# A change to a kernel

A Trainium2 kernel in raw Bass. Each change is traced through the code before it is run; then its result is given, and at the end why.

## The inputs

From the reference program:

~~~python
kernel_name = 'mk_seq_postln_d1_jaxref_r8_bd0da1'
_drawn_inputs = setup_inputs
def setup_inputs(seed: int=0):
    np.random.seed(seed)
    _w = jnp.asarray
    def _L0_attn_setup():
        import jax, jax.numpy as jnp
        import numpy as np
        B, T, D, H = (4, 256, 128, 16)
        HD = D // H
        EPS = 1e-05
        NEG = 10000000000.0
        key = jax.random.key(seed)
        k1, k2, k3 = jax.random.split(key, 3)
        return {'target': jax.random.normal(k1, (B, T, D), dtype=jnp.float32), 'w_qkv': jax.random.normal(k2, (D, 3 * D), dtype=jnp.float32) * 0.02, 'w_proj': jax.random.normal(k3, (D, D), dtype=jnp.float32) * (0.02 / np.sqrt(24.0)), 'b_proj': jnp.zeros((D,), dtype=jnp.float32), 'ln_gamma': jnp.ones((D,), dtype=jnp.float32), 'ln_beta': jnp.zeros((D,), dtype=jnp.float32)}
    _L0_attn_in = _L0_attn_setup()
    def _L0_ffn_setup():
        import jax, jax.numpy as jnp
        import numpy as np
        B, S, D, E, F = (2, 128, 128, 14, 256)
        key = jax.random.key(seed)
        k0, k1, k2, k3 = jax.random.split(key, 4)
        h = jax.random.normal(k0, (B, S, D), jnp.float32)
        gate_w = jax.random.normal(k1, (E, D), jnp.float32) * 0.02
        w1 = jax.random.normal(k2, (E, D, F), jnp.float32) * (1.0 / np.sqrt(D).astype(np.float32))
        b1 = jnp.zeros((E, F), jnp.float32)
        w2 = jax.random.normal(k3, (E, F, D), jnp.float32) * (1.0 / np.sqrt(F).astype(np.float32))
        b2 = jnp.zeros((E, D), jnp.float32)
        return {'h': h, 'gate_w': gate_w, 'w1': w1, 'b1': b1, 'w2': w2, 'b2': b2}
    _L0_ffn_in = _L0_ffn_setup()
    _d = {'L0_attn_target': _L0_attn_in['target'], 'L0_attn_w_qkv': _L0_attn_in['w_qkv'], 'L0_attn_w_proj': _L0_attn_in['w_proj'], 'L0_attn_b_proj': _L0_attn_in['b_proj'], 'L0_attn_ln_gamma': _L0_attn_in['ln_gamma'], 'L0_attn_ln_beta': _L0_attn_in['ln_beta'], 'L0_ffn_gate_w': _L0_ffn_in['gate_w'], 'L0_ffn_w1': _L0_ffn_in['w1'], 'L0_ffn_b1': _L0_ffn_in['b1'], 'L0_ffn_w2': _L0_ffn_in['w2'], 'L0_ffn_b2': _L0_ffn_in['b2']}
    _x0 = _d['L0_attn_target']
    _d['L0_attn_target'] = jax.random.normal(jax.random.fold_in(jax.random.key(seed), 1), (16, 256, 128), dtype=_x0.dtype)
    del _x0
    return _d
def setup_inputs(seed=0):
    import zlib
    import numpy as np
    out = dict(_drawn_inputs(seed))
    spreads = {'L0_attn_b_proj': (0.0, 0.1),
     'L0_attn_ln_gamma': (1.0, 0.2),
     'L0_attn_ln_beta': (0.0, 0.1),
     'L0_ffn_b1': (0.0, 0.349),
     'L0_ffn_b2': (0.0, 0.1)}
    factors = {'L0_attn_w_qkv': 8.0, 'L0_attn_w_proj': 8.0}
    for name, (base, spread) in spreads.items():
        noise = np.random.default_rng([zlib.crc32(name.encode()), seed]).standard_normal(out[name].shape)
        drawn = base * np.exp(spread * noise) if base else spread * noise
        out[name] = jnp.asarray(drawn.astype(out[name].dtype))
    for name, factor in factors.items():
        out[name] = (out[name] * factor).astype(out[name].dtype)
    return out
~~~

## The kernel

This version passes the check below. Parts that the changes do not touch are left out, as marked.

~~~python
from contextlib import ExitStack
import concourse.bass as bass
from concourse import mybir
F32 = mybir.dt.float32
BF16 = mybir.dt.bfloat16
U32 = mybir.dt.uint32
I32 = mybir.dt.int32
ALU = mybir.AluOpType
ACT = mybir.ActivationFunctionType
X = mybir.AxisListType.X
P = 128
H = 16
EPS = 1e-5
NEG = -1e30
def after(eng, sem, count):
    if not isinstance(count, int) or count > 0:
        eng.wait_ge(sem, count)
def transformer_layer(nc, x, w_qkv, w_proj, b_proj, ln_gamma, ln_beta, gate_w, w1, b1, w2, b2, out):
    B, T, D = x.shape
    E, _, F = w1.shape
    HD = D // H
    SCALE = float(HD) ** -0.5
    TT = T // P
    NT = B * TT
    FC = F // P
    NP = H // 2
    SHIFT = 96
    assert D == P and T == 2 * P and H * HD == P
    N = B * T
    REGION = N + P
    ROW = D + 1
    XR = 6
    TILES = -(-(2 * N // P + E - 1) // XR) * XR
    PADS = TT + 1
    EXPERT_BITS = 4
    BLOCK_BITS = 10
    assert E <= 1 << EXPERT_BITS and EXPERT_BITS * XR <= 24
    assert REGION % P == 0 and E * (REGION // P) < 1 << BLOCK_BITS and XR % 2 == 0
    def on(s):
        return not isinstance(s, int) or 0 <= s < B
    def early(t):
        return isinstance(t, int) and t < 4
    def is_tile(s):
        return not isinstance(s, int) or 0 <= s < TILES
    sorted_rows = nc.dram_tensor("sorted_rows", (E * REGION + P, ROW), F32, kind="Internal").ap()
    results = nc.dram_tensor("results", (2 * N, D), F32, kind="Internal").ap()
    x_tiles = x.rearrange("b (i p) d -> b p i d", p=P)
    out_chunks = out.rearrange("(c b) (i p) d -> c p (b i) d", b=2, p=P)
    with ExitStack() as ctx:
        def sb(name, shape, dt=F32):
            return ctx.enter_context(nc.sbuf_tensor(name, shape, dt))
        def ps(name, shape, dt=F32):
            return ctx.enter_context(nc.psum_tensor(name, shape, dt))
        def sem(name):
            return ctx.enter_context(nc.semaphore(name))
# ... lines 56 to 71 left out
        earlier = sb("earlier", [P, P], BF16)
        ones_bf = sb("ones_bf", [P, P], BF16)
        region_at = sb("region_at", [P, E])
        tile_no = sb("tile_no", [P, 1])
        tile_no_i = sb("tile_no_i", [P, 1], I32)
# ... lines 77 to 121 left out
        both = sb("both", [P, TT, E], BF16)
        seen = sb("seen", [P, E], BF16)
        row_of = sb("row_of", [P, TT, E])
# ... lines 125 to 145 left out
        CH = 2 * TT
        NCH = NT // CH
# ... lines 148 to 167 left out
        S = [ps(f"S{i}", [P, 1024]) for i in range(2)]
        M = [ps(f"M{i}", [P, 512]) for i in range(2)]
        O = ps("O", [P, 512])
        G = ps("G", [P, 512])
# ... lines 172 to 206 left out
        o_copied = sem("o_copied")
# ... lines 208 to 235 left out
        numbered = sem("numbered")
        iotas = sem("iotas")
        chosen_done = sem("chosen_done")
        both_done = sem("both_done")
        seen_done = sem("seen_done")
        rank_ready = sem("rank_ready")
        rank_read = sem("rank_read")
# ... lines 243 to 280 left out
        FIRST, LAST = 5, 5 + (B - 5) // 3 * 3
        def run(eng, body):
            for t in range(FIRST):
                body(t, t % 3, t // 3)
            with eng.Fori(0, (LAST - FIRST) // 3) as i:
                for k in range(3):
                    body(i * 3 + (FIRST + k), (FIRST + k) % 3, i + (FIRST + k) // 3)
            for t in range(LAST, B + 5):
                body(t, t % 3, t // 3)
        def run_tiles(eng, body):
            for s in range(XR):
                body(s, s % XR, s // XR)
            with eng.Fori(0, TILES // XR - 1) as i:
                for k in range(XR):
                    body(i * XR + (XR + k), k, i + 1)
            for s in range(TILES, TILES + 3):
                body(s, s % XR, s // XR)
        def x3(c, i):
            return x2_all[:, 2 * c + i // TT, (i % TT) * D:(i % TT) * D + D]
        def run_chunks(eng, *stages):
            def body(c, half):
                for lag, stage in stages:
                    if not isinstance(c, int) or 0 <= c - lag < NCH:
                        stage(c - lag, (half - lag) % 2)
            for c in range(4):
                body(c, c % 2)
            with eng.Fori(0, NCH // 2 - 2) as i:
                for half in range(2):
                    body(i * 2 + (4 + half), half)
            for c in range(NCH, NCH + 4):
                body(c, c % 2)
        M_UNITS = []
        for p in range(NP):
            M_UNITS.append((1, 2 * p, 2))
            if p % 2:
                M_UNITS.append((0, 2 * p - 2, 4))
        NM = len(M_UNITS)
        def s_unit(t, u):
            return (t - 2, u - 2) if u >= 2 else (t - 3, u + NP - 2)
        def pv_quad(t, u):
            return {1: (t - 3, 2), 3: (t - 3, 3), 5: (t - 2, 0), 7: (t - 2, 1)}.get(u)
        def wait_apart(eng, sem, count, *more):
            if not isinstance(count, int):
                count = eng.to_reg(count)
            elif count <= 0:
                return
            eng.wait_ge(weights_in, 96)
            for s in (sem, *more):
                eng.wait_ge(s, count)
        def zeroed(stack):
            return stack.rearrange("p h q -> p (h q)").bitcast(U32)
        def experts_of(eng, turn):
            return eng.value_load(expert_word[0:1, bass.ds(turn, 1)], min_val=0, max_val=(1 << EXPERT_BITS * XR) - 1)
        def expert(word, q):
            return ((word >> EXPERT_BITS * q) & ((1 << EXPERT_BITS) - 1)).with_bounds(min_val=0, max_val=E - 1)
        block = ctx.enter_context(nc.Block())
        @block.sync
        def _(sp):
# ... lines 339 to 342 left out
            for to, row in ((bproj_all, b_proj), (gamma_all, ln_gamma), (beta_all, ln_beta)):
                sp.dma_start(to[:, :], row.rearrange("(o d) -> o d", o=1).broadcast_to([P, D])).then_inc(weights_in, 16)
            def load_experts(t):
                by_expert = experts[:, :].rearrange("p (e n) -> p e n", e=E)
                w2_parts = [(by_expert[:, :, AT_W2 + c * D:AT_W2 + c * D + D], w2[:, c * P:c * P + P].rearrange("e f d -> f e d"))
                            for c in range(FC)]
                b1_parts = [(by_expert[:, :, AT_B1 + c], b1[:, c * P:c * P + P].rearrange("e f -> f e")) for c in range(FC)]
                b2_part = (by_expert[:, :, AT_B2:AT_W2], b2.rearrange("(o e) d -> o e d", o=1).broadcast_to([P, E, D]))
                w1_part = (by_expert[:, :, 0:F], w1.rearrange("e d f -> d e f"))
                with nc.allow_non_contiguous_dma(reason="small"):
                    for to, part in {1: [w1_part], 2: w2_parts, 3: [b2_part, *b1_parts]}[t]:
                        sp.dma_start(to, part).then_inc(experts_in, 16)
            def body(t, r, lap):
                if on(t + 1):
                    after(sp, xT_ready, t - 1)
# ... lines 358 to 381 left out
                if isinstance(t, int) and t == B + 3:
                    sp.wait_ge(iotas, 6)
                    sp.dma_start(sorted_rows[bass.ds(E * REGION, P)], pad[:, 0]).then_inc(padded, 16)
                    sp.wait_ge(pad_rows_done, 1)
# ... lines 386 to 394 left out
            def load_rows(s, q, turn):
                if is_tile(s):
                    if q % 2 == 0:
                        blocks[0] = sp.value_load(block_word[0:1, bass.ds(turn * (XR // 2) + q // 2, 1)], min_val=0,
                                                  max_val=(1 << 2 * BLOCK_BITS) - 1)
                    n = (blocks[0] >> BLOCK_BITS * (q % 2)) & ((1 << BLOCK_BITS) - 1)
                    n = n.with_bounds(min_val=0, max_val=E * (REGION // P))
                    wait_apart(sp, rows_turned, s - XR + 1, ids_copied)
                    sp.dma_start(rows[:, q], sorted_rows[bass.ds(n * P, P)]).then_inc(rows_in[q], 16)
# ... lines 404 to 407 left out
            def load(c, half):
                wait_apart(sp, got_in[half], 16 * (c - half))
                for k in range(2):
                    sp.dma_start(got[k][:, bass.ts(c, CH)], by_chunk[c, k]).then_inc(got_in[half], 16)
            def store(c, half):
                wait_apart(sp, fin_done, c + 1)
                sp.dma_start(out_chunks[c], fin[:, half]).then_inc(out_sent[half], 16)
# ... lines 415 to 418 left out
        def _(pool):
# ... lines 420 to 430 left out
            def more_constants():
# ... lines 432 to 439 left out
                pool.memset(v_aug[:, :, :, :, HD:HD + 1], 1.0).then_inc(consts_p, 1)
                pool.memset(earlier[:, :], 1.0).then_inc(iotas, 1)
                pool.memset(pad[:, :, :], 0.0).then_inc(iotas, 1)
                pool.iota(place[:, :, :, :].rearrange("p b i k -> p (b i) k"), pattern=[[P, NT], [N, 2]], base=0,
                          channel_multiplier=1).then_inc(iotas, 1)
                pool.iota(tile_no_i[:, :], pattern=[[0, 1]], base=0, channel_multiplier=1).then_inc(iotas, 1)
                pool.wait_ge(iotas, 4)
                pool.affine_select(out=earlier[:, :], in_=earlier[:, :], compare_op=ALU.is_gt, fill=0.0, base=0,
                                   pattern=[[1, P]], channel_multiplier=-1).then_inc(iotas, 1)
                pool.memset(pad[:, :, D:ROW].bitcast(U32), 2 * N).then_inc(iotas, 1)
            pool.wait_ge(weights_in, 96)
            def body(t, r, lap):
                for u in range(NP):
                    s, n = s_unit(t, u)
# ... lines 454 to 463 left out
                    if u == 2 and on(t - 4):
# ... lines 465 to 467 left out
                        pool.wait_ge(yg_done, t - 3)
                        pool.tensor_tensor(ys[:, :, :], yg[:, :, :], x_beta[:, :, :], ALU.add).then_inc(ys_done, 1)
                    if u == (0 if early(t) else 3) and on(t):
                        after(pool, stacked[r], 16 * 12 * lap)
# ... lines 472 to 478 left out
                    if u == 5 and on(t - 3):
                        pool.wait_ge(xres_in[r], 16 * lap)
                        after(pool, y_ready, t - 3)
                        xr = xres[:, (r - 3) % 3]
                        pool.tensor_tensor(x_bproj[:, :, :], xr, bproj_all[:, None, :].broadcast_to([P, TT, D]),
                                           ALU.add).then_inc(residuals, 1)
                        after(pool, ys_done, t - 3)
                        pool.tensor_tensor(x_beta[:, :, :], xr, beta_all[:, None, :].broadcast_to([P, TT, D]),
                                           ALU.add).then_inc(residuals, 1)
                    if u in (2, 5, 6, 7) and on(t - 5):
                        n = (2, 5, 6, 7).index(u)
# ... lines 490 to 494 left out
                        pool.indirect_dma_start(sorted_rows, bass.IndirectOffsetOnAxis(
                            ap=row_no[:, q * 2 * TT + n:q * 2 * TT + n + 1], axis=0), x2[:, q, n % 2, n // 2], None).then_inc(scattered[q], 16)
            run(pool, body)
            def send(s, q, turn):
                if is_tile(s - 3):
                    q = (q - 3) % XR
                    wait_apart(pool, y_biased, s - 2)
                    pool.indirect_dma_start(results, bass.IndirectOffsetOnAxis(ap=y_rows[:, q, D:ROW].bitcast(U32), axis=0),
                                            y_rows[:, q, 0:D], None, bounds_check=2 * N - 1, oob_is_err=False).then_inc(sent[q], 16)
            run_tiles(pool, send)
            def add_up(c, half):
                pool.wait_ge(clipped_done, c + 1)
                residual = x2_all[:, bass.ts(c, 2), :].rearrange("p b (i d) -> p (b i) d", d=D)
                pool.tensor_tensor(residual, clipped[:, half], residual, ALU.add).then_inc(x3_done, 1)
            def invert(c, half):
                after(pool, fin_done, c - 1)
                pool.wait_ge(moe_var, c + 1)
                pool.tensor_tensor(rstd3[:, half], var_eps3[:, :], minus_half[:, :], ALU.pow).then_inc(moe_rstd, 1)
            run_chunks(pool, (1, add_up), (2, invert))
        @block.scalar
        def _(act):
            act.wait_ge(consts, 6)
            act.activation(warm[:, :], minus_half[:, 0:1], ACT.Exp).then_inc(warmed, 1)
            def body(t, r, lap):
                for u in range(NP):
                    s, n = s_unit(t, u)
# ... lines 521 to 563 left out
            def layers(s, q, turn):
                if is_tile(s):
                    act.wait_ge(rows_turned, s + 1)
                    after(act, h_ready, 2 * s - 2)
                    act.copy(rows_t[:, q % 2], (G, O)[q % 2][:, 0:P]).then_inc(rows_copied, 1)
                if is_tile(s - 1):
                    after(act, layer2_done, s - 2)
                    for f in range(FC):
                        act.wait_ge(h_ready, FC * (s - 1) + f + 1)
                        act.activation(hT[:, (q - 1) % 2, f], hidden[(q - 1) % 2 * FC + f], ACT.Gelu,
                                       bias=expert_now[:, (q - 1) % XR, AT_B1 + f:AT_B1 + f + 1]).then_inc(gelu_done, 1)
            run_tiles(act, layers)
            def weigh(c, half):
                act.wait_ge(got_in[half], 16 * (c - half) + 32)
                after(act, acc_done, c - 1)
                for i in range(CH):
                    last = act.activation(weighted[:, half, i], got[1][:, CH * c + i], ACT.Copy, scale=wgt[:, CH * c + i, 1:2])
                last.then_inc(weighted_done, 1)
            def finish(c, half):
                act.wait_ge(minus_mean_done, c + 1)
                after(act, out_sent[half], 8 * (c - half))
                for i in range(CH):
                    last = act.activation(fin[:, half, i], x3(c, i), ACT.Identity, bias=minus_mean[:, half, i:i + 1],
                                          scale=rstd3[:, half, i:i + 1])
                last.then_inc(fin_done, 1)
            run_chunks(act, (1, weigh), (3, finish))
        @block.vector
        def _(dve):
            dve.memset(zeroed(q_stack[:, 0]), 0).then_inc(queries_zeroed[0], 1)
            def more_constants():
                for i in (1, 2):
                    dve.memset(zeroed(q_stack[:, i]), 0).then_inc(queries_zeroed[i], 1)
                dve.memset(ones_bf[:, :], 1.0).then_inc(numbered, 1)
                dve.memset(ones_e[:, :], 1.0).then_inc(numbered, 1)
                dve.memset(seen[:, :], 0.0).then_inc(seen_done, 1)
                for e in range(E):
                    dve.memset(expert_no[:, e:e + 1], float(e)).then_inc(numbered, 1)
                    dve.memset(region_at[:, e:e + 1], float(e * REGION)).then_inc(numbered, 1)
                for q in range(XR):
                    dve.memset(expert_unit[:, q:q + 1], float(1 << EXPERT_BITS * q)).then_inc(numbered, 1)
                for q in range(2):
                    dve.memset(block_unit[:, q:q + 1], float(1 << BLOCK_BITS * q)).then_inc(numbered, 1)
                dve.wait_ge(iotas, 4)
                dve.tensor_copy(tile_no[:, :], tile_no_i[:, :]).then_inc(numbered, 1)
            dve.wait_ge(weights_in, 96)
            dve.tensor_copy(wqk[:, :, :].rearrange("p w (d h) -> p w d h", d=HD),
                            wqk_raw[:, 0:2 * D].rearrange("p (w h d) -> p w d h", w=2, h=H)).then_inc(consts_v, 1)
            dve.wait_ge(gate_turned, 1)
            dve.tensor_copy(gate_t[:, :], M[0][:, 0:E]).then_inc(consts_v, 1)
            def split(t, r):
                dve.wait_ge(h_split, t + 1)
                after(dve, l_split, t)
                dve.tensor_tensor(rest[:, :, :], G[:, :].rearrange("p (w q) -> p w q", w=2), part_h[:, r],
                                  ALU.subtract).then_inc(rest_left, 1)
                if isinstance(t, int) and t == 0:
                    more_constants()
            def body(t, r, lap):
                if on(t) and early(t):
                    split(t, r)
                for u in range(NP):
                    if u == 1 and on(t - 5):
                        dve.wait_ge(rank_ready, t - 4)
                        dve.tensor_tensor(row_of[:, :, :], O[:, 0:TT * E].rearrange("p (i e) -> p i e", i=TT),
                                          region_at[:, None, :].broadcast_to([P, TT, E]), ALU.add).then_inc(rank_read, 1)
                    if u < NM // 2 and on(t - 1):
                        for i in (2 * u, 2 * u + 1):
                            half, h0, nh = M_UNITS[i]
                            dve.wait_ge(m_ready, NM * (t - 1) + i + 1)
                            if i == 0:
                                after(dve, shift_made, t - 3)
                            dve.tensor_reduce(row_max[:, (r - 1) % 3, h0:h0 + nh, half],
                                              M[i % 2][:, :].rearrange("p (h k) -> p h k", h=nh), X, ALU.max).then_inc(m_reduced, 1)
                    if u == 1 and on(t - 5):
                        dve.tensor_tensor(seen[:, :], seen[:, :], both[:, 0], ALU.add).then_inc(row_done, 1)
                        dve.wait_ge(rank_read, t - 4)
                        for i in range(TT):
                            dve.tensor_tensor(row_chosen[:, 2 * i:2 * i + 2], chosen[:, i],
                                              row_of[:, i, None, :].broadcast_to([P, 2, E]), ALU.mult).then_inc(row_done, 1)
                        dve.wait_ge(row_done, (TT + 2) * (t - 5) + TT + 1)
                        dve.tensor_reduce(row_f[:, :], row_chosen[:, :, :], X, ALU.add).then_inc(row_done, 1)
                        dve.tensor_tensor(seen[:, :], seen[:, :], both[:, 1], ALU.add).then_inc(seen_done, 1)
                        wait_apart(dve, row_done, (TT + 2) * (t - 4))
                        q = (r - 5) % 3
                        dve.tensor_copy(row_no[:, q * 2 * TT:(q + 1) * 2 * TT], row_f[:, :]).then_inc(row_ready, 1)
                    if u == 1 and isinstance(t, int) and t == B + 3:
                        dve.wait_ge(counts_ready, 1)
                        dve.tensor_tensor(pad_row[:, :], G[:, 0:E], region_at[:, :], ALU.add).then_inc(pad_rows_done, 1)
                    if u == 0 and on(t - 5):
                        dve.wait_ge(top_kept, 2 * (t - 4))
                        for k in range(2):
                            dve.tensor_tensor(chosen[:, :, k], top_i_f[:, :, k, None].broadcast_to([P, TT, E]),
                                              expert_no[:, None, :].broadcast_to([P, TT, E]), ALU.is_equal).then_inc(chosen_done, 1)
                        dve.wait_ge(chosen_done, 2 * (t - 4))
                        dve.tensor_tensor(both[:, :, :], chosen[:, :, 0], chosen[:, :, 1], ALU.add).then_inc(both_done, 1)
                    if u == 0 and on(t - 4):
                        dve.wait_ge(y_ready, t - 3)
                        for i in range(TT):
                            dve.bn_stats(stats[:, i], y[:, i]).then_inc(stats_done, 1)
# ... lines 662 to 664 left out
                        dve.wait_ge(stats_done, 2 * TT * (t - 3))
                        dve.tensor_scalar(var_eps[:, :], moments[:, :, 1], EPS, None, ALU.add).then_inc(var_done, 1)
                    if u == 1 and on(t - 4):
                        dve.wait_ge(rstd_done, t - 3)
# ... lines 669 to 674 left out
                    if u == 3 and on(t - 4):
# ... lines 676 to 681 left out
                        dve.wait_ge(stats2_done, 2 * TT * (t - 3))
                        dve.tensor_scalar(var_eps2[:, :], moments2[:, :, 1], EPS, None, ALU.add).then_inc(var2_done, 1)
                    if u == 5 and on(t - 4):
                        dve.wait_ge(rstd2_done, t - 3)
# ... lines 686 to 693 left out
                    if u in (4, 5) and on(t - 3):
# ... lines 695 to 700 left out
                        dve.tensor_tensor(heads[:, i].rearrange("p (h d) -> p h d", h=H), turned[:, :, 0:HD],
                                          inv_sum[:, i, :, None].broadcast_to([P, H, HD]), ALU.mult).then_inc(o_normed, 1)
                    if u == 6 and on(t - 1):
                        dve.wait_ge(m_reduced, NM * t)
                        after(dve, shift_turned, t - 3)
                        b = (r - 1) % 3
                        dve.tensor_scalar(shift[:, b, 0], row_max[:, b], -1.0, None, ALU.mult).then_inc(shift_hi, 1)
                        dve.wait_ge(shift_hi, t)
                        dve.scalar_tensor_tensor(out=shift[:, b, 1], in0=row_max[:, b], scalar=-1.0, in1=shift[:, b, 0],
# ... lines 710 to 714 left out
                        for i in range(TT):
                            dve.max(top_v[:, i], logits[:, (r - 4) % 3, i]).then_inc(top_done, 1)
                        for i in range(TT):
                            wait_apart(dve, top_done, TT * (t - 4) + i + 1)
                            dve.max_index(top_i[:, i], top_v[:, i], logits[:, (r - 4) % 3, i]).then_inc(index_done, 1)
                        dve.wait_ge(index_done, TT * (t - 3))
                        dve.tensor_copy(top_v_all[:, t - 4], top_v[:, :, 0:2]).then_inc(top_kept, 1)
                        dve.tensor_copy(top_i_f[:, :, :], top_i[:, :, 0:2]).then_inc(top_kept, 1)
                    if u == 7 and on(t - 3):
                        dve.wait_ge(proj_ready, t - 2)
                        dve.wait_ge(residuals, 2 * (t - 3) + 1)
                        after(dve, yn_done, t - 3)
                        dve.tensor_tensor(y[:, :, :], G[:, 0:T].rearrange("p (i d) -> p i d", i=TT), x_bproj[:, :, :],
                                          ALU.add).then_inc(y_ready, 1)
            run(dve, body)
            dve.wait_ge(top_kept, 2 * B)
            tv = top_v_all[:, :, :, :].rearrange("p b i k -> p (b i) k")
            dve.tensor_tensor(diff[:, :], tv[:, :, 1], tv[:, :, 0], ALU.subtract).then_inc(diff_done, 1)
            dve.wait_ge(exp2_done, 1)
            dve.tensor_scalar(esum[:, :], exp2[:, :], 1.0, None, ALU.add).then_inc(wt, 1)
            dve.wait_ge(wt, 1)
            dve.reciprocal(wgt[:, :, 0], esum[:, :]).then_inc(wt, 1)
            dve.wait_ge(wt, 2)
            dve.tensor_tensor(wgt[:, :, 1], wgt[:, :, 0], exp2[:, :], ALU.mult).then_inc(wt, 1)
            dve.wait_ge(counts_ready, 2)
            dve.tensor_scalar(rounded[:, :], G[:, 0:E], float(P - 1), None, ALU.add).then_inc(table, 1)
            dve.wait_ge(table, 1)
            dve.tensor_scalar(tiles_i[:, :], rounded[:, :], P.bit_length() - 1, None, ALU.arith_shift_right).then_inc(table, 1)
            wait_apart(dve, table, 2)
            dve.tensor_copy(tiles[:, :], tiles_i[:, :]).then_inc(table, 1)
            dve.wait_ge(table, 3)
            dve.tensor_tensor_scan(tiles_end[:, :], ones_e[:, :], tiles[:, :], 0.0, ALU.mult, ALU.add).then_inc(table, 1)
            dve.tensor_scalar(skip[:, :], tiles[:, :], -1.0, float(REGION // P), ALU.mult, ALU.add).then_inc(table, 1)
            dve.wait_ge(table, 5)
            dve.tensor_scalar(ended[:, :], tiles_end[:, :], tile_no[:, 0:1], None, ALU.is_le).then_inc(table, 1)
            dve.wait_ge(table, 6)
            dve.tensor_tensor(skipped[:, :], ended[:, :], skip[:, :], ALU.mult).then_inc(table, 1)
            dve.tensor_reduce(n_ended[:, :], ended[:, :], X, ALU.add).then_inc(table, 1)
            dve.wait_ge(table, 8)
            dve.tensor_reduce(n_skipped[:, :], skipped[:, :], X, ALU.add).then_inc(table, 1)
            dve.tensor_scalar(tile_f[:, 0:1], n_ended[:, :], float(E - 1), None, ALU.min).then_inc(tile_f_done, 1)
            dve.wait_ge(table, 9)
            dve.tensor_tensor(tile_f[:, 1:2], tile_no[:, :], n_skipped[:, :], ALU.add).then_inc(tile_f_done, 1)
            dve.wait_ge(tile_turned, 1)
            dve.tensor_tensor(expert_part[:, :].rearrange("p (i q) -> p i q", q=XR),
                              G[0:1, 0:TILES].rearrange("p (i q) -> p i q", q=XR),
                              expert_unit[:, None, :].broadcast_to([1, TILES // XR, XR]), ALU.mult).then_inc(tile_parts, 1)
            dve.scalar_tensor_tensor(out=block_part[:, :].rearrange("p (i q) -> p i q", q=2),
                                     in0=G[0:1, P:P + TILES].rearrange("p (i q) -> p i q", q=2), scalar=float(E * (REGION // P)),
                                     in1=block_unit[:, None, :].broadcast_to([1, TILES // 2, 2]),
                                     op0=ALU.min, op1=ALU.mult).then_inc(tile_parts, 1)
            dve.wait_ge(tile_parts, 2)
            dve.tensor_reduce(expert_sum[:, :], expert_part[:, :].rearrange("p (i q) -> p i q", q=XR), X, ALU.add).then_inc(tile_sums, 1)
            dve.tensor_reduce(block_sum[:, :], block_part[:, :].rearrange("p (i q) -> p i q", q=2), X, ALU.add).then_inc(tile_sums, 1)
            dve.wait_ge(tile_sums, 2)
            dve.tensor_copy(expert_word[:, :], expert_sum[:, :]).then_inc(words_done, 1)
# ... lines 771 to 775 left out
            def layers(s, q, turn):
# ... lines 777 to 787 left out
                if is_tile(s - 3):
                    slot = (q - 3) % XR
                    dve.wait_ge(layer2_done, s - 2)
                    dve.tensor_tensor(y_rows[:, slot, 0:D], M[(q - 3) % 2][:, 0:D], expert_now[:, slot, AT_B2:AT_W2],
                                      ALU.add).then_inc(y_biased, 1)
            run_tiles(dve, layers)
            def add_up(c, half):
                dve.wait_ge(got_in[half], 16 * (c - half) + 32)
                for i in range(CH):
                    last = dve.scalar_tensor_tensor(out=first[:, i], in0=got[0][:, CH * c + i], scalar=wgt[:, CH * c + i, 0:1],
                                                    in1=x2_all[:, 2 * c + i // TT, (i % TT) * D:(i % TT) * D + D],
                                                    op0=ALU.mult, op1=ALU.add)
                last.then_inc(first_done, 1)
                dve.wait_ge(first_done, c + 1)
                dve.wait_ge(weighted_done, c + 1)
                dve.tensor_tensor(acc[:, :, :], first[:, :, :], weighted[:, half], ALU.add).then_inc(acc_done, 1)
                dve.wait_ge(acc_done, c + 1)
                after(dve, x3_done, c - 1)
                dve.tensor_scalar(clipped[:, half], acc[:, :, :], 100.0, -100.0, ALU.min, ALU.max).then_inc(clipped_done, 1)
            def measure(c, half):
                wait_apart(dve, x3_done, c + 1)
                for i in range(CH):
                    last = dve.bn_stats(stats3[:, i], x3(c, i))
                last.then_inc(stats3_done, 1)
                wait_apart(dve, stats3_done, c + 1)
                for i in range(CH):
                    last = dve.bn_aggr(moments3[:, i], stats3[:, i])
                last.then_inc(moe_aggr, 1)
                dve.wait_ge(moe_aggr, c + 1)
                dve.tensor_scalar(var_eps3[:, :], moments3[:, :, 1], EPS, None, ALU.add).then_inc(moe_var, 1)
            def centre(c, half):
                dve.wait_ge(moe_rstd, c + 1)
                after(dve, fin_done, c - 1)
                dve.scalar_tensor_tensor(out=minus_mean[:, half], in0=moments3[:, :, 0], scalar=-1.0, in1=rstd3[:, half],
                                         op0=ALU.mult, op1=ALU.mult).then_inc(minus_mean_done, 1)
            run_chunks(dve, (1, add_up), (3, centre), (2, measure))
        @block.tensor
        def _(pe):
            pe.wait_ge(consts, 6)
            pe.wait_ge(weights_in, 96)
            pe.transpose(M[0][:, 0:E], gate_raw[:, :], ident[0:E, 0:E]).then_inc(gate_turned, 1)
            pe.wait_ge(consts_v, 2)
            def scores(t, r, s, n):
                after(pe, exp_done, NP * s + n - 1)
                if n == 0:
                    pe.wait_ge(shifted, 16 * (s + 1))
                    if isinstance(t, int) and t == 2:
                        pe.wait_ge(numbered, 3 + 2 * E + XR + 2)
                        pe.wait_ge(stack_ones, 1)
                b = (r - (2 if n < NP - 2 else 3)) % 3
                for j in range(2):
                    h = 2 * n + j
                    pe.matmul(S[n % 2][:, j * T:j * T + T], k_stack[:, b, h, 0:P], q_stack[:, b, h, :],
                              start=(j == 0), stop=True, skip_group_check=True)
                for j in range(2):
                    h = 2 * n + j
                    last = pe.matmul(S[n % 2][:, 2 * T + j * P:2 * T + j * P + P], k_stack[:, b, h, P:T],
                                     q_stack[:, b, h, P:T], start=(j == 0), stop=True, skip_group_check=True)
                if n % 2:
                    for at, step in ((0, T), (2 * T, P)):
                        diag = S[n % 2][:, at:at + 2 * step].rearrange("p (h q) -> p h q", h=2)[:, :, 0:P]
                        last = pe.matmul(diag, causal_neg[:, :], ident_bf[:, None, :].broadcast_to([P, 2, P]), start=False,
                                         stop=True, skip_group_check=True)
                last.then_inc(s_ready, 1)
            def maxima(t, r, lap, i):
                half, h0, nh = M_UNITS[i]
                keys = P * (half + 1)
                if i == 0:
                    pe.wait_ge(stacked[(r - 1) % 3], 16 * 12 * (lap + (r - 1) // 3 + 1))
                    if on(t - 5):
                        pe.wait_ge(logits_done, t - 4)
                if i == 1 and on(t - 2):
                    pe.wait_ge(shift_copied, t - 1)
                after(pe, m_reduced, NM * (t - 1) + i - 1)
                b = (r - 1) % 3
                bank = M[i % 2]
                for j in range(nh):
                    pe.matmul(bank[:, j * keys:j * keys + keys], q_stack[0:SHIFT, b, h0 + j, half * P:half * P + P],
                              k_stack[0:SHIFT, b, h0 + j, 0:keys], start=(j == 0), stop=False, skip_group_check=True)
                diag = bank[:, :].rearrange("p (h k) -> p h k", h=nh)[:, :, keys - P:keys]
                pe.matmul(diag, ident_bf[:, :], causal_neg[:, None, :].broadcast_to([P, nh, P]), start=False, stop=True,
                          skip_group_check=True).then_inc(m_ready, 1)
            def values(t, r, s, k):
                pe.wait_ge(masked, NP // 2 * s + k + 1)
# ... lines 872 to 880 left out
                for j in range(4):
                    h = 4 * k + j
                    pe.matmul(O[32 * j:32 * j + 32, at:at + T], v_aug[:, b, 0, h], probs[:, h // 2, (h % 2) * T:(h % 2) * T + T],
                              start=True, stop=False, skip_group_check=True)
                for j in range(4):
                    h = 4 * k + j
                    last = pe.matmul(O[32 * j:32 * j + 32, at + P:at + T], v_aug[:, b, 1, h],
                                     probs[:, h // 2, 2 * T + (h % 2) * P:2 * T + (h % 2) * P + P],
                                     start=False, stop=True, skip_group_check=True)
                last.then_inc(pv_done, 1)
            def turn_heads(t, i):
                for k in range(4):
                    last = pe.transpose(G[:, k * P:k * P + P], heads_t[:, k, i * P:i * P + P], ident[:, :])
                last.then_inc(o_turned, 1)
            def turn_x(t, r, lap):
                if on(t - 4):
                    pe.wait_ge(y_ready, t - 3)
                elif on(t - 1):
                    pe.wait_ge(rest_left, t)
                pe.wait_ge(x_in[r], 16 * (lap + 1))
                for i in range(TT):
                    last = pe.transpose(G[:, i * P:i * P + P], xin[:, r, i], ident[:, :])
                last.then_inc(xT_ready, 1)
            def project(t, r):
                pe.wait_ge(xT_copied, t + 1)
                for w in range(2):
                    last = pe.matmul(G[:, w * T:w * T + T], wqk[:, w], xT[:, r], start=True, stop=True)
                last.then_inc(qk_ready, 1)
            def body(t, r, lap):
                for u in range(NP):
                    s, n = s_unit(t, u)
                    if on(s):
                        scores(t, r, s, n)
                    if u == 0 and on(t) and early(t):
                        turn_x(t, r, lap)
                        project(t, r)
                    if u == 1 and on(t - 5):
                        pe.wait_ge(both_done, t - 4)
                        pe.wait_ge(seen_done, t - 4)
                        if on(t - 3):
                            pe.wait_ge(o_copied, 2 * (t - 3) + 1)
                        for i in range(TT):
                            rank = O[:, i * E:i * E + E]
                            pe.matmul(rank, earlier[:, :], both[:, i], start=True, stop=False, skip_group_check=True)
                            for j in range(i):
                                pe.matmul(rank, ones_bf[:, :], both[:, j], start=False, stop=False, skip_group_check=True)
                            last = pe.matmul(rank, ones_bf[:, :], seen[:, :], start=False, stop=True, skip_group_check=True)
                        last.then_inc(rank_ready, 1)
                    if u == 1 and isinstance(t, int) and t == B + 3:
                        pe.wait_ge(seen_done, B)
                        pe.wait_ge(y_ready, B)
                        pe.matmul(G[:, 0:E], ones_bf[:, :], seen[:, :], start=True, stop=True).then_inc(counts_ready, 1)
                    if u < NM // 2 and on(t - 1):
                        maxima(t, r, lap, 2 * u)
                        maxima(t, r, lap, 2 * u + 1)
                    if u == 1 and on(t) and not early(t):
                        turn_x(t, r, lap)
                    if u == 2 and on(t) and not early(t):
                        project(t, r)
                    if u == 4 and on(t - 3):
                        pe.wait_ge(o_copied, 2 * (t - 2))
                        if on(t):
                            pe.wait_ge(rest_left, t + 1)
                        elif on(t - 4):
                            pe.wait_ge(y_ready, t - 3)
                        turn_heads(t, 0)
                    if u == 4 and on(t):
                        if on(t - 3):
                            pe.wait_ge(o_copied, 2 * (t - 2))
                        if on(t - 1):
                            pe.wait_ge(v_copied, t)
                        pe.wait_ge(xT_copied, t + 1)
                        for i in range(TT):
                            last = pe.matmul(O[:, i * P:i * P + P], xT[:, r, i * P:i * P + P], wqk_raw[:, 2 * D:3 * D],
                                             start=True, stop=True)
                        last.then_inc(v_ready, 1)
                    if u == 5 and on(t - 3):
                        pe.wait_ge(o_normed, 2 * (t - 3) + 1)
                        turn_heads(t, 1)
                    if pv_quad(t, u) and on(pv_quad(t, u)[0]):
                        if u == 1 and on(t - 5):
                            pe.wait_ge(rank_read, t - 4)
                        if u == 5 and on(t):
                            pe.wait_ge(v_copied, t + 1)
                        values(t, r, *pv_quad(t, u))
                    if u == 6 and on(t - 4):
                        pe.wait_ge(x2_done, t - 3)
                        if on(t - 1):
                            pe.wait_ge(m_reduced, NM * t)
                        after(pe, logits_done, t - 4)
                        for i in range(TT):
                            last = pe.transpose(M[0][:, i * P:i * P + P], x2[:, (r - 4) % 3, 0, i, 0:D], ident[:, :])
                        last.then_inc(x2T_ready, 1)
                    if u == 6 and on(t - 3):
                        pe.wait_ge(o_normed, 2 * (t - 2))
                        for i in range(TT):
                            last = pe.transpose(G[:, i * P:i * P + P], heads[:, i], ident[:, :])
                        last.then_inc(on_turned, 1)
                    if u == 7 and on(t - 4):
                        pe.wait_ge(x2T_copied, t - 3)
                        for i in range(TT):
                            last = pe.matmul(M[0][:, T + i * E:T + i * E + E], x2T[:, (r - 4) % 3, i * P:i * P + P], gate_t[:, :],
                                             start=True, stop=True)
                        last.then_inc(gate_ready, 1)
                    if u == 7 and on(t - 1):
# ... lines 986 to 988 left out
                    if u == 7 and on(t - 3):
                        pe.wait_ge(on_copied, t - 2)
                        for i in range(TT):
                            last = pe.matmul(G[:, i * P:i * P + P], heads_n_t[:, i * P:i * P + P], wproj[:, :],
                                             start=True, stop=True)
                        last.then_inc(proj_ready, 1)
            run(pe, body)
            pe.wait_ge(seen_done, B + 1)
            pe.wait_ge(pad_rows_done, 1)
            pe.matmul(G[:, 0:E], ones_bf[:, :], seen[:, :], start=True, stop=True).then_inc(counts_ready, 1)
            pe.wait_ge(tile_f_done, 2)
            for w in range(2):
# ... lines 1001 to 1005 left out
            pe.wait_ge(exp_done, NP * B)
            pe.wait_ge(m_reduced, NM * B)
            def layers(s, q, turn):
                if is_tile(s):
# ... lines 1010 to 1012 left out
                if is_tile(s - 1):
# ... lines 1014 to 1016 left out
                    for f in range(FC):
                        pe.matmul(hidden[(q - 1) % 2 * FC + f], expert_now[:, (q - 1) % XR, f * P:f * P + P], rows_t[:, (q - 1) % 2],
                                  start=True, stop=True).then_inc(h_ready, 1)
                if is_tile(s - 2):
                    pe.wait_ge(gelu_done, FC * (s - 1))
# ... lines 1022 to 1027 left out
_INS = ['L0_attn_target', 'L0_attn_w_qkv', 'L0_attn_w_proj', 'L0_attn_b_proj', 'L0_attn_ln_gamma', 'L0_attn_ln_beta',
        'L0_ffn_gate_w', 'L0_ffn_w1', 'L0_ffn_b1', 'L0_ffn_w2', 'L0_ffn_b2']
_OUTS = [((16, 256, 128), 'float32')]
def kernel(**inputs):
# ... lines 1032 to 1037 left out
    for name in _INS:
        a = _np.ascontiguousarray(inputs[name])
        arrays[f"in_{name}_dram"] = a
        args.append(nc.dram_tensor(f"in_{name}_dram", a.shape, _mybir.dt.from_np(a.dtype), kind="ExternalInput").ap())
    for i, (shape, dtype) in enumerate(_OUTS):
        dt = _mybir.dt.from_np(_np.dtype(dtype))
        args.append(nc.dram_tensor(f"out_{i}_dram", shape, dt, kind="ExternalOutput").ap())
# ... lines 1045 to 1049 left out
~~~

## The check

Each version is built for the chip and then run in the instruction-level simulator with its race detector on. The run must end, and the outputs must be finite and agree with the reference within bounds. A version can fail by a data race, a semaphore race, a deadlock, NaN or inf, wrong values, a read of memory that it has not written, or a refusal by the build. The simulator fills memory that was never written with NaN and refuses most reads of bytes that still belong to an earlier tile.

## Change 1, to the kernel above

~~~diff
--- before.py
+++ after.py
@@ -318,7 +318,7 @@
         def s_unit(t, u):
             return (t - 2, u - 2) if u >= 2 else (t - 3, u + NP - 2)
         def pv_quad(t, u):
-            return {1: (t - 3, 2), 3: (t - 3, 3), 5: (t - 2, 0), 7: (t - 2, 1)}.get(u)
+            return {2: (t - 3, 2), 3: (t - 3, 3), 5: (t - 2, 0), 7: (t - 2, 1)}.get(u)
         def wait_apart(eng, sem, count, *more):
             if not isinstance(count, int):
                 count = eng.to_reg(count)
@@ -603,8 +603,6 @@
                     dve.memset(expert_unit[:, q:q + 1], float(1 << EXPERT_BITS * q)).then_inc(numbered, 1)
                 for q in range(2):
                     dve.memset(block_unit[:, q:q + 1], float(1 << BLOCK_BITS * q)).then_inc(numbered, 1)
-                dve.wait_ge(iotas, 4)
-                dve.tensor_copy(tile_no[:, :], tile_no_i[:, :]).then_inc(numbered, 1)
             dve.wait_ge(weights_in, 96)
             dve.tensor_copy(wqk[:, :, :].rearrange("p w (d h) -> p w d h", d=HD),
                             wqk_raw[:, 0:2 * D].rearrange("p (w h d) -> p w d h", w=2, h=H)).then_inc(consts_v, 1)
@@ -621,10 +619,6 @@
                 if on(t) and early(t):
                     split(t, r)
                 for u in range(NP):
-                    if u == 1 and on(t - 5):
-                        dve.wait_ge(rank_ready, t - 4)
-                        dve.tensor_tensor(row_of[:, :, :], O[:, 0:TT * E].rearrange("p (i e) -> p i e", i=TT),
-                                          region_at[:, None, :].broadcast_to([P, TT, E]), ALU.add).then_inc(rank_read, 1)
                     if u < NM // 2 and on(t - 1):
                         for i in (2 * u, 2 * u + 1):
                             half, h0, nh = M_UNITS[i]
@@ -633,6 +627,10 @@
                                 after(dve, shift_made, t - 3)
                             dve.tensor_reduce(row_max[:, (r - 1) % 3, h0:h0 + nh, half],
                                               M[i % 2][:, :].rearrange("p (h k) -> p h k", h=nh), X, ALU.max).then_inc(m_reduced, 1)
+                    if u == 1 and on(t - 5):
+                        dve.wait_ge(rank_ready, t - 4)
+                        dve.tensor_tensor(row_of[:, :, :], O[:, 0:TT * E].rearrange("p (i e) -> p i e", i=TT),
+                                          region_at[:, None, :].broadcast_to([P, TT, E]), ALU.add).then_inc(rank_read, 1)
                     if u == 1 and on(t - 5):
                         dve.tensor_tensor(seen[:, :], seen[:, :], both[:, 0], ALU.add).then_inc(row_done, 1)
                         dve.wait_ge(rank_read, t - 4)
@@ -727,6 +725,8 @@
                         dve.tensor_tensor(y[:, :, :], G[:, 0:T].rearrange("p (i d) -> p i d", i=TT), x_bproj[:, :, :],
                                           ALU.add).then_inc(y_ready, 1)
             run(dve, body)
+            dve.wait_ge(iotas, 4)
+            dve.tensor_copy(tile_no[:, :], tile_no_i[:, :]).then_inc(numbered, 1)
             dve.wait_ge(top_kept, 2 * B)
             tv = top_v_all[:, :, :, :].rearrange("p b i k -> p (b i) k")
             dve.tensor_tensor(diff[:, :], tv[:, :, 1], tv[:, :, 0], ALU.subtract).then_inc(diff_done, 1)
@@ -746,6 +746,7 @@
             dve.tensor_tensor_scan(tiles_end[:, :], ones_e[:, :], tiles[:, :], 0.0, ALU.mult, ALU.add).then_inc(table, 1)
             dve.tensor_scalar(skip[:, :], tiles[:, :], -1.0, float(REGION // P), ALU.mult, ALU.add).then_inc(table, 1)
             dve.wait_ge(table, 5)
+            dve.wait_ge(numbered, 3 + 2 * E + XR + 2)
             dve.tensor_scalar(ended[:, :], tiles_end[:, :], tile_no[:, 0:1], None, ALU.is_le).then_inc(table, 1)
             dve.wait_ge(table, 6)
             dve.tensor_tensor(skipped[:, :], ended[:, :], skip[:, :], ALU.mult).then_inc(table, 1)
@@ -832,7 +833,7 @@
                 if n == 0:
                     pe.wait_ge(shifted, 16 * (s + 1))
                     if isinstance(t, int) and t == 2:
-                        pe.wait_ge(numbered, 3 + 2 * E + XR + 2)
+                        pe.wait_ge(numbered, 2 + 2 * E + XR + 2)
                         pe.wait_ge(stack_ones, 1)
                 b = (r - (2 if n < NP - 2 else 3)) % 3
                 for j in range(2):
@@ -914,18 +915,6 @@
                     if u == 0 and on(t) and early(t):
                         turn_x(t, r, lap)
                         project(t, r)
-                    if u == 1 and on(t - 5):
-                        pe.wait_ge(both_done, t - 4)
-                        pe.wait_ge(seen_done, t - 4)
-                        if on(t - 3):
-                            pe.wait_ge(o_copied, 2 * (t - 3) + 1)
-                        for i in range(TT):
-                            rank = O[:, i * E:i * E + E]
-                            pe.matmul(rank, earlier[:, :], both[:, i], start=True, stop=False, skip_group_check=True)
-                            for j in range(i):
-                                pe.matmul(rank, ones_bf[:, :], both[:, j], start=False, stop=False, skip_group_check=True)
-                            last = pe.matmul(rank, ones_bf[:, :], seen[:, :], start=False, stop=True, skip_group_check=True)
-                        last.then_inc(rank_ready, 1)
                     if u == 1 and isinstance(t, int) and t == B + 3:
                         pe.wait_ge(seen_done, B)
                         pe.wait_ge(y_ready, B)
@@ -933,6 +922,18 @@
                     if u < NM // 2 and on(t - 1):
                         maxima(t, r, lap, 2 * u)
                         maxima(t, r, lap, 2 * u + 1)
+                    if u == 1 and on(t - 5):
+                        pe.wait_ge(both_done, t - 4)
+                        pe.wait_ge(seen_done, t - 4)
+                        if on(t - 3):
+                            pe.wait_ge(o_copied, 2 * (t - 3) + 1)
+                        for i in range(TT):
+                            rank = O[:, i * E:i * E + E]
+                            pe.matmul(rank, earlier[:, :], both[:, i], start=True, stop=False, skip_group_check=True)
+                            for j in range(i):
+                                pe.matmul(rank, ones_bf[:, :], both[:, j], start=False, stop=False, skip_group_check=True)
+                            last = pe.matmul(rank, ones_bf[:, :], seen[:, :], start=False, stop=True, skip_group_check=True)
+                        last.then_inc(rank_ready, 1)
                     if u == 1 and on(t) and not early(t):
                         turn_x(t, r, lap)
                     if u == 2 and on(t) and not early(t):
@@ -958,7 +959,7 @@
                         pe.wait_ge(o_normed, 2 * (t - 3) + 1)
                         turn_heads(t, 1)
                     if pv_quad(t, u) and on(pv_quad(t, u)[0]):
-                        if u == 1 and on(t - 5):
+                        if u == 2 and on(t - 5):
                             pe.wait_ge(rank_read, t - 4)
                         if u == 5 and on(t):
                             pe.wait_ge(v_copied, t + 1)
~~~

### Trace

1. Hunks in order.
   - `pv_quad`: quad (t-3, 2) moves from u=1 to u=2 (bank O, `pv_done`).
   - `more_constants` (vector): loses `wait_ge(iotas, 4)` and the `tile_no` copy (`numbered`).
   - Vector u=1: the `row_of` read of O (`rank_ready`, `rank_read`) moves behind the reduces of M.
   - After `run(dve, body)`: the `iotas` wait and the `tile_no` copy arrive; a `numbered` wait goes before `ended`.
   - `scores`: the `numbered` count drops from 3+... to 2+....
   - Tensor u=1: the rank matmuls into O move behind the `t == B + 3` counts matmul (bank G) and behind `maxima` (M).
   - The `rank_read` guard follows the quad to u=2.

2. `numbered` counts. E=14 and XR=6. The memsets give 1 (`ones_bf`) + 1 (`ones_e`) + 28 + 6 + 2 = 38, and the new wait asks 2+28+6+2 = 38. The `tile_no` copy makes 39, which is what the wait before `ended` asks. Can the 39th increment stand in for a memset at the t=2 wait? The copy sits after `run(dve, body)`, whose `m_ready` waits need tensor work issued after that wait, so it cannot.

3. `tile_no`. The copy waits `iotas` 4, which covers the iota into `tile_no_i`. Its first printed reader, `ended`, waits for `numbered` 39; `tile_f[:, 1:2]` reads later, after `table` 9. Data is in place. Readers of `place` lie in unprinted lines; the printed chain through `residuals` into `y_ready` follows Pool's constants only if unseen lines call `more_constants` early, so that point stays open.

4. The quad at u=2. Does it overwrite O before the vector engine reads the ranks? The guard `if u == 2 and on(t - 5): pe.wait_ge(rank_read, t - 4)` stands before `values`. The quad order on `pv_done`, 2, 3, 0, 1, is unchanged. The quad still precedes the `o_copied` 2*(t-2) wait at u=4. Part of `values` is left out; nothing printed conflicts.

5. Rank against maxima in a middle trip, t=8. Tensor at u=1: maxima 2 and 3, then rank, which waits `both_done` 4 and `seen_done` 4. Vector at u=0 reduces units 0 and 1 and makes `both` for s=3. At u=1 it reduces 2 and 3, then waits `rank_ready` 4. `seen_done` is 1 (the memset) plus s=0..2, so 4. Both engines use the same order, and the trip runs through.

6. The last trips. B=16, so LAST = 5 + 11//3*3 = 14, and the tail runs t=14..20 with integers. The trip t=19 = B+3 takes the special branch. Tensor at u=1 now meets, in this order:
   `if u == 1 and isinstance(t, int) and t == B + 3:` with `pe.wait_ge(seen_done, B)`, which is 16, and only afterwards
   `if u == 1 and on(t - 5):` with the rank matmuls for s=14 and `then_inc(rank_ready, 1)`.
   Can `seen_done` reach 16 without that rank? Printed increments are one from the memset and one per s from `dve.tensor_tensor(seen..., both[:, 1]...)`; the add of `both[:, 0]` increments `row_done`. When trip 19 starts, s=0..13 can be finished.

7. The sum is 1 + 14 = 15, one short of 16. The sixteenth increment belongs to s=14, in vector trip t=19, u=1. Before it stands `dve.wait_ge(rank_ready, t - 4)`, which is 15. Ranks for s=0..13 give `rank_ready` 14; the fifteenth is the rank of s=14, behind the tensor wait. So tensor waits for `seen_done` 16, vector waits for `rank_ready` 15, and each needs the other.

8. Could another increment break the circle? The last `seen_done` wait, `pe.wait_ge(seen_done, B + 1)` after the loop, is 17 = 1 + 16 updates, the rank wait `seen_done` t-4 asks 1 at t=5, and the printed increments of step 6 give exactly these, so the count has no spare increment. The vector queue is strict FIFO and blocks at its wait. In the tensor engine, the Trainium skill states that matmuls start and complete in program order, with only weight loads pulled ahead, so the rank cannot overtake the counts matmul. In the earlier order the rank came first, and the wait for 16 was then reachable.

9. Remaining places. At t=20 the rank is never reached. On trips 5 to 18 the special branch is absent, so nothing stops earlier. `maxima` is off at t=19 because `on(18)` is false, so its move plays no part.

10. Weighing. The circle of steps 6 to 8 follows from fixed counts and program order, so it is met on every schedule. The `place` question of step 3 is only possible and rests on unseen lines. The run is forecast to stop at t=19 with tensor waiting on `seen_done` and vector on `rank_ready`: a deadlock.

Verdict before the run: it deadlocks (chance of passing: 2 in 100).

### Result

The version deadlocked.

~~~text
DeadlockException: Deadlock detected!
simulate(): machine quiescent with 22 timeline(s) still parked — deadlock:
  core 0 I-1427: parked on SemWait { wait: SyncWait { sync_type: semaphore, id: 155, ant_name: Some("yn_done"), wait_mode: sem_ge_imm, wait_value: Some(16), wait_reg: None }, receive_overhead_ns: 35 }
  core 0 I-2236: parked on SemWait { wait: SyncWait { sync_type: semaphore, id: 163, ant_name: Some("x2T_ready"), wait_mode: sem_ge_imm, wait_value: Some(16), wait_reg: None }, receive_overhead_ns: 8 }
[cut]
~~~

## Trying a fix

Steps 6 to 8 found this fault: at t=19 the counts matmul waits `seen_done` 16 ahead of the fifteenth rank. The shown waits, `yn_done` 16 and `x2T_ready` 16, are likely further work held up there; the cut message shows 2 of 22 parked timelines. The counts block has to follow the rank.

~~~diff
--- before.py
+++ after.py
@@ -916,8 +916,4 @@
                         turn_x(t, r, lap)
                         project(t, r)
-                    if u == 1 and isinstance(t, int) and t == B + 3:
-                        pe.wait_ge(seen_done, B)
-                        pe.wait_ge(y_ready, B)
-                        pe.matmul(G[:, 0:E], ones_bf[:, :], seen[:, :], start=True, stop=True).then_inc(counts_ready, 1)
                     if u < NM // 2 and on(t - 1):
                         maxima(t, r, lap, 2 * u)
@@ -935,4 +931,8 @@
                             last = pe.matmul(rank, ones_bf[:, :], seen[:, :], start=False, stop=True, skip_group_check=True)
                         last.then_inc(rank_ready, 1)
+                    if u == 1 and isinstance(t, int) and t == B + 3:
+                        pe.wait_ge(seen_done, B)
+                        pe.wait_ge(y_ready, B)
+                        pe.matmul(G[:, 0:E], ones_bf[:, :], seen[:, :], start=True, stop=True).then_inc(counts_ready, 1)
                     if u == 1 and on(t) and not early(t):
                         turn_x(t, r, lap)
~~~

At t=19 the rank of s=14 needs only `seen_done` 15, its `rank_ready` 15 frees the vector engine, and `seen_done` 16 then frees the counts matmul. The rank stays behind `maxima`, so the change keeps its aim. The vector engine updates `seen` for s=15 only after the next rank, which follows the counts in tensor order. The remaining risk is a second fault hidden until now, such as the moved `iotas` wait and unseen readers of `place`. Chance of passing: 88 in 100.

The patched version passed the check.

The run confirms that the patch cures the cycle; it was not run on a chip. The change stays whole, and no order beyond the original's rank before counts is added. The forecast's "needs only `seen_done` 15" is false: the rank also waits `both_done` 15. The cause's "likely" is needed only for `yn_done`, whose increments are in left-out lines; the sixteenth `x2T_ready` is printed in tensor trip t=19, u=6, behind the blocked wait. The counts matmul after the loop already follows the ranks. The moved `iotas` wait was not tested alone.

## Why change 1 failed

In an in-order stream, a wait must not stand ahead of the instruction whose signal leads to the awaited increment. The rule comes from the code's counts and from the Trainium skill's page on debugging hangs, which lists an unsatisfiable set of semaphore waits as a hang cause. Before the change the rank block stood ahead of the counts block, so the wait for B could be met. A chip would be expected to hang too (not run).

The trace in hindsight. The forecast was right, and steps 6 to 8 decided it. The recounts hold: 38 and 39 for `numbered`, LAST = 14, tail t=14..20, and `seen_done` 4 at t=8. Step 3 left `place` open on unseen lines, and step 4 leaned on the partly hidden `values`. The patched version keeps the moved `tile_no` copy, the count of 38 and the quad at u=2, so in the simulator those doubts raise no objection; they settle nothing about the chip.

To carry over. When a block that signals another engine is moved later in an in-order instruction stream, check every wait it now stands behind, including one in a branch taken on a single trip, and count whether that wait needs the moved block's own signal.
